# Selective state-space block followed by a group-routed mixture-of-experts layer

A Trainium2 kernel in raw Bass, and a series of changes to it. Each change is traced through the code, then its result is given.

The kernel takes 16 chunks of 512 tokens through a software pipeline: `groups()` walks passes of 16 groups, and each engine's block walks the same list. In one pass different stages handle different chunks: normalization and input projection run ahead, the scan handles the current chunk, and output projection, routing and the experts follow. The tensor engine fills one shared PSUM bank `FP` in the order of `FILLS`, and `bank_free` makes each fill wait until the scalar engine has emptied the previous one. The sync engine moves data between HBM and SBUF, and the vector and Pool engines do the scans and the elementwise work. All order between engines comes from explicit semaphore counts, some of which `Steps` and `filled` compute from names.

## The inputs

The reference program's inputs, by name, type and shape:

~~~text
L0_attn_x: float32 [8, 1024, 256]
L0_attn_norm_w: float32 [256]
L0_attn_in_proj_w: float32 [256, 1024]
L0_attn_conv_w: float32 [512, 1, 4]
L0_attn_conv_b: float32 [512]
L0_attn_A_log: float32 [512, 16]
L0_attn_D: float32 [512]
L0_attn_x_proj_w: float32 [512, 33]
L0_attn_dt_proj_w: float32 [1, 512]
L0_attn_dt_proj_b: float32 [512]
L0_attn_out_proj_w: float32 [512, 256]
L0_ffn_gate_weight: float32 [16, 256]
L0_ffn_e_bias: float32 [16]
L0_ffn_gate_proj: float32 [16, 128, 256]
L0_ffn_up_proj: float32 [16, 128, 256]
L0_ffn_down_proj: float32 [16, 256, 128]
~~~

## The kernel

This version passes the check below. Parts that the changes do not touch are left out, as marked.

~~~python
from contextlib import ExitStack
import numpy as np
import concourse.bass as bass
from concourse import mybir
F32 = mybir.dt.float32
I32 = mybir.dt.int32
ALU = mybir.AluOpType
ACT = mybir.ActivationFunctionType
AX = mybir.AxisListType
P = 128
BATCH, SEQ, DM = (8, 1024, 256)
DI, NS, TAPS = (512, 16, 4)
NE, NG, DE, TOPK, TOPG = (16, 4, 128, 4, 2)
CH = 512
TB = CH // P
KM = DM // P
MT = DI // P
HALVES = SEQ // CH
NC = BATCH * HALVES
SG = 4
CB = P // SG
NSIG = NS // SG
NBETA = P // CB
GPC = MT * NSIG
NGRP = NC * GPC
HIST = TAPS - 1
NH, NTH, NWD = (3, 3, 4)
DVE_CONV = (0, 1)
PE_CONV = (2, 3)
MOFF = 10
LN_EPS, RMS_EPS = (1e-05, 1e-06)
RSQRT_MAGIC = float(1597463007)
assert NSIG == 4 and NBETA == 4 and MT == 4 and NE == GPC and KM == 2 and TB == 4
FILLS = ['b2', 'k2', 'r0', 'r1', 'b3', 'k3', 'z0', 'xp', 'x0', 'x1', 'rt', 'db', 'z1', 'ct', 'z2', 'z3', 'xT0', 'xT1', 'b0', 'b1']
E_FILLS = ('xT0', 'xT1', 'b0', 'b1')
P_FILLS = ('r0', 'r1', 'x0', 'x1', 'rt', 'ct')
FREED_BY = dict(xT0='xT0', xT1='xT1', b0='tap0', b1='tap1', b2='raw2', b3='raw3', k2='tap2', k3='tap3', z0='z0', z1='z1', z2='z2', z3='z3', xp='xd', db='dt', r0='rev0', r1='rev1', x0='x2T0', x1='x2T1', rt='sig', ct='cmT')
def in_e(p):
    return 0 <= p + 2 < NC
def in_f(p):
    return 0 <= p + 1 < NC
def in_p(p):
    return 0 <= p - 1 < NC
def fills_of(p):
    return [f for f in FILLS if (in_e(p) if f in E_FILLS else in_p(p) if f in P_FILLS else in_f(p))]
FILL_NO = {pf: k for k, pf in enumerate([(p, f) for p in range(-2, NC + 1) for f in fills_of(p)])}
FILL_AT = {k: pf for pf, k in FILL_NO.items()}
def rsqrt_names(tag):
    return [f'{tag}_half', f'{tag}_guess'] + [f'{tag}_{s}{n}' for n in range(3) for s in ('a', 'b', 'y')]
class Steps:
    def __init__(self, sem, names):
        self.sem, self.names, self.per = (sem, names, len(names))
        assert len(set(names)) == len(names)
    def at(self, c, name):
        return c * self.per + self.names.index(name) + 1
def sandwich_kernel(nc, x, w_in, w_out, w_gu, w_dn, w_x, w_rt, cols, alog, ebias, consts, sel_dt, out):
    with ExitStack() as ctx:
        def sb(name, shape, dt=F32):
            return ctx.enter_context(nc.sbuf_tensor(name, shape, dt))
        def pb(name):
            return ctx.enter_context(nc.psum_tensor(name, [P, 512], F32))
        def sem(name):
            return ctx.enter_context(nc.semaphore(name))
        def scratch(name, shape):
            return nc.dram_tensor(name, shape, F32, kind='Internal').ap()
# ... lines 66 to 69 left out
        def tokens(t, c):
            return t.rearrange('(c b p) h -> c p b h', b=TB, p=P)[c]
        def channels(t, c):
            return t.rearrange('(c m p) t -> c p m t', m=MT, p=P)[c]
# ... lines 74 to 80 left out
        A = sb('A', [P, GPC * NBETA])
# ... lines 82 to 92 left out
        not_first = Cst[:, P + CB + NG * NG:P + CB + NG * NG + TB * NE]
        to_y = Cst[:, P + CB + NG * NG + TB * NE:]
        xin = sb('xin', [P, TB, DM])
        DX = sb('DX', [P, MT, CH])
        flat = DX[:, :, :].rearrange('p m t -> p (m t)')
        rn = flat[:, 0:TB * DM].rearrange('p (b h) -> p b h', b=TB)
        xT = sb('xT', [P, KM, CH])
        R = flat[:, 0:8 * TB * NE].rearrange('p (k e) -> p k e', k=8)
        my = sb('my', [P, TB, DM])[:, :, :]
        xd = sb('xd', [2 * NS + 1, CH])
        cmT = sb('cmT', [NE, CH])
        XB = sb('XB', [P, MT, HIST + CH])
        dt = XB[:, :, HIST:HIST + CH]
        XC = sb('XC', [P, 2, MT, CH])
        SZ = sb('SZ', [P, 2, MT, CH])
        ln1 = sb('ln1', [P, NC, 2, TB])
        e_s = sb('e_s', [P, 3, TB])
        e_nb = sb('e_nb', [P, TB])
        dtr = sb('dtr', [P, 2, NBETA, CH])
        dxr = sb('dxr', [P, 2, NBETA, CH])
# ... lines 113 to 132 left out
        MY = [pb('MY0'), pb('MY1')]
# ... lines 134 to 153 left out
        ld_cm = [sem(f'ld_cm{k}') for k in range(2)]
        ld_wd = [sem(f'ld_wd{k}') for k in range(NWD)]
        st_dt, st_dx, st_xd, st_cm = (sem(k) for k in ('st_dt', 'st_dx', 'st_xd', 'st_cm'))
        st_out = [sem(f'st_out{k}') for k in range(2)]
        block = ctx.enter_context(nc.Block())
        early = [(Cst, consts), (Cols, cols), (Win, w_in), (A, alog), (Wx, w_x), (SelDt, sel_dt)]
        late = [(Wout, w_out), (Wrt, w_rt), (Ebias, ebias), (Wgu, w_gu)]
        def filled(p, f):
            return FILL_NO[p, f] + 1
        def expert_at(G):
            q = G - GPC - MOFF
            return q if 0 <= q < NC * NE else None
        def groups():
            for p in range(-2, NC + 2):
                for g in range(GPC):
                    yield (p, g, p * GPC + g)
        @block.sync
        def _(sp):
            def load_weights(lot, done):
                for t, src in lot:
                    sp.dma_start(t[tuple((slice(None) for _ in src.shape))], src).then_inc(done, 16)
            def load_xin(c):
                if c > 0:
                    sp.wait_ge(fp_full, filled(c - 3, 'xT1'))
                sp.dma_start(xin[:, :, :], tokens(x, c)).then_inc(ld_xin, 16)
            def load_dt(M):
                if M % MT == 0:
                    sp.wait_ge(st_dt, 16 * (M // MT + 1))
                if M >= 2:
                    sp.wait_ge(s_dA, (M - 1) * NSIG * NBETA)
                src = dt_d.rearrange('(M c b) t -> M c (b t)', b=NBETA, c=CB)[M]
                sp.dma_start(dtr[:, M % 2, :, :].rearrange('p b t -> p (b t)'), src.unsqueeze(1).broadcast_to([CB, SG, NBETA * CH])).then_inc(ld_dt[M % 2], 16)
            def load_dx(M, k):
                if M % MT == 0:
                    sp.wait_ge(st_dx, 16 * (M // MT + 1))
                if M >= 2:
                    sp.wait_ge(s_u, (M - 1) * NSIG)
                src = dx_d.rearrange('(M c k b) t -> M k c (b t)', k=2, b=2, c=CB)[M, k]
                sp.dma_start(dxr[:, M % 2, 2 * k:2 * k + 2, :].rearrange('p b t -> p (b t)'), src.unsqueeze(1).broadcast_to([CB, SG, 2 * CH])).then_inc(ld_dx[2 * (M % 2) + k], 16)
            def load_B(c, s):
                if s == 0:
                    sp.wait_ge(st_xd, 16 * (c + 1))
                if c > 0:
                    sp.wait_ge(s_u, c * GPC - NSIG + s + 1)
                src = bc_d.rearrange('(c k s g) t -> c k s g t', c=NC, k=2, s=NSIG)[c, 0, s]
                sp.dma_start(Bb[:, s, :], src.unsqueeze(0).broadcast_to([CB, SG, CH])).then_inc(ld_B[s], 16)
            def load_C(c, s):
                if c > 0:
                    sp.wait_ge(s_c, c * GPC - NSIG + s + 1)
                src = bc_d.rearrange('(c k s g) t -> c k s g t', c=NC, k=2, s=NSIG)[c, 1, s]
                sp.dma_start(Cb[:, s, :], src.unsqueeze(0).broadcast_to([CB, SG, CH])).then_inc(ld_C[s], 16)
            def load_cm(q):
                if q % NE == 0:
                    sp.wait_ge(st_cm, 16 * (q // NE + 1))
                if q >= 2:
                    sp.wait_ge(m_a, q - 1)
                sp.dma_start(cmb[:, q % 2, :], cm_d[q].partition_broadcast(P)).then_inc(ld_cm[q % 2], 16)
            def load_wd(q):
                if q >= NWD:
                    sp.wait_ge(m_d, q - NWD + 1)
                sp.dma_start(Wdn[:, q % NWD, :], w_dn[:, q % NE, :]).then_inc(ld_wd[q % NWD], 16)
            load_xin(0)
            load_weights(early, ld_w)
            for p, g, G in groups():
                c = p + 1
                q = expert_at(G - 1)
                if q is not None:
                    load_cm(q)
                q = expert_at(G)
                if q is not None:
                    load_wd(q)
                if in_f(p):
                    if g == 8:
                        sp.wait_ge(f_act.sem, f_act.at(c, 'xd'))
                        sp.dma_start(bc_d.rearrange('(c r) t -> c r t', c=NC)[c], xd[0:2 * NS, :]).then_inc(st_xd, 16)
                    if g == 10:
                        sp.wait_ge(f_act.sem, f_act.at(c, 'dt'))
                        sp.dma_start(channels(dt_d, c), dt).then_inc(st_dt, 16)
                    if g == 11:
                        sp.wait_ge(f_dve.sem, f_dve.at(c, 'dx'))
                        sp.dma_start(channels(dx_d, c), DX[:, :, :]).then_inc(st_dx, 16)
                if in_p(p) and g == 10:
                    sp.wait_ge(p_act.sem, p_act.at(p - 1, 'cmT'))
                    sp.dma_start(cm_d.rearrange('(c e) t -> c e t', c=NC)[p - 1], cmT[:, :]).then_inc(st_cm, 16)
                if 0 <= p < NC:
                    M = p * MT
# ... lines 240 to 274 left out
        def _(pe):
            pe.wait_ge(ld_w, 16 * len(early))
            pe.wait_ge(w_dve, 2)
            def bank_free(p, f):
                k = FILL_NO[p, f]
                if k > 0:
                    p0, f0 = FILL_AT[k - 1]
                    if f0 in P_FILLS:
                        pe.wait_ge(p_act.sem, p_act.at(p0 - 1, FREED_BY[f0]))
                    else:
                        pe.wait_ge(f_act.sem, f_act.at(p0 + (2 if f0 in E_FILLS else 1), FREED_BY[f0]))
            def e_turn(p, q):
                c = p + 2
                bank_free(p, f'xT{q}')
                if q == 0:
                    pe.wait_ge(e_act.sem, e_act.at(c, 'xr'))
                for b in range(TB):
                    mm = pe.transpose(FP[:, b * P:(b + 1) * P], xin[:, b, q * P:(q + 1) * P], ident)
                mm.then_inc(fp_full, 1)
            def f_in(p, f):
                c = p + (2 if f in E_FILLS else 1)
                bank_free(p, f)
                if f == 'b0':
                    pe.wait_ge(f_act.sem, f_act.at(c, 'xT1'))
                c0 = (int(f[1]) + (MT if f[0] == 'z' else 0)) * P
                for q in range(KM):
                    mm = pe.matmul(FP[:, :], Win[:, q, c0:c0 + P], xT[:, q, :], start=q == 0, stop=q == KM - 1)
                mm.then_inc(fp_full, 1)
            def f_conv(p, m):
                c = p + 1
# ... lines 305 to 311 left out
            def f_x(p):
                c = p + 1
                bank_free(p, 'xp')
                pe.wait_ge(f_act.sem, f_act.at(c, 'silu_x'))
                for m in range(MT):
                    mm = pe.matmul(FP[0:2 * NS + 1, :], Wx[:, m, :], XC[:, c % 2, m, :], start=m == 0, stop=m == MT - 1)
                mm.then_inc(fp_full, 1)
            def f_dt(p):
                c = p + 1
                bank_free(p, 'db')
                pe.wait_ge(f_act.sem, f_act.at(c, 'xd'))
                pe.matmul(FP[:, :], SelDt[:, :], xd[:, :], start=True, stop=True).then_inc(fp_full, 1)
            def p_out(p, k):
                c = p - 1
# ... lines 326 to 329 left out
                for b in (2 * k, 2 * k + 1):
# ... lines 331 to 333 left out
                    mm = pe.matmul(o, ident, rn[:, b, :], start=False, stop=True)
                mm.then_inc(fp_full, 1)
            def p_turn(p, q):
                c = p - 1
                bank_free(p, f'x{q}')
                if q == 0:
                    pe.wait_ge(p_act.sem, p_act.at(c, 'x2'))
                for b in range(TB):
                    mm = pe.transpose(FP[:, b * P:(b + 1) * P], rn[:, b, q * P:(q + 1) * P], ident)
                mm.then_inc(fp_full, 1)
            def p_route(p):
                c = p - 1
                bank_free(p, 'rt')
                pe.wait_ge(p_act.sem, p_act.at(c, 'x2T1'))
                for b in range(TB):
                    for q in range(KM):
                        mm = pe.matmul(FP[:, b * NE:(b + 1) * NE], x2T[:, c % 2, q, b * P:(b + 1) * P], Wrt[:, q, :], start=q == 0, stop=q == KM - 1)
                mm.then_inc(fp_full, 1)
            def p_comb(p):
                c = p - 1
                bank_free(p, 'ct')
                pe.wait_ge(p_dve.sem, p_dve.at(c, 'comb'))
                for b in range(TB):
                    mm = pe.transpose(FP[0:NE, b * P:(b + 1) * P], comb[:, b * NE:(b + 1) * NE], ident)
                mm.then_inc(fp_full, 1)
            def gate(q):
                c, e = divmod(q, NE)
                if e == 0:
                    pe.wait_ge(p_act.sem, p_act.at(c, 'x2T1'))
                if q >= 1:
                    pe.wait_ge(m_v, q)
                for k in range(KM):
                    mm = pe.matmul(Gp[:, :], Wgu[:, k, e, 0:DE], x2T[:, c % 2, k, :], start=k == 0, stop=k == KM - 1)
                mm.then_inc(m_g, 1)
            def up(q):
                c, e = divmod(q, NE)
                if q >= 1:
                    pe.wait_ge(m_w, q)
                for k in range(KM):
                    mm = pe.matmul(Up[:, :], Wgu[:, k, e, DE:2 * DE], x2T[:, c % 2, k, :], start=k == 0, stop=k == KM - 1)
                mm.then_inc(m_u, 1)
            def down(q):
                c, e = divmod(q, NE)
                pe.wait_ge(m_a, q + 1)
                pe.wait_ge(ld_wd[q % NWD], 16 * (q // NWD + 1))
                if e == 0 and c > 0:
                    pe.wait_ge(z_act.sem, z_act.at(c - 1, 'my'))
                for b in range(TB):
                    mm = pe.matmul(MY[b // 2][:, (b % 2) * DM:(b % 2 + 1) * DM], th[:, q % NTH, b * P:(b + 1) * P], Wdn[:, q % NWD, :], start=e == 0 and b % 2 == 0, stop=e == NE - 1 and b % 2 == 1)
                mm.then_inc(m_d, 1)
            def add_states(G):
                c, m, s = (G // GPC, G // NSIG % MT, G % NSIG)
                if s == 0:
                    if G > 0:
                        pe.wait_ge(y_gate, G // NSIG)
                    pe.wait_ge(f_act.sem, f_act.at(c, 'silu_x'))
                    pe.matmul(Y[:, :], Ddiag[:, m, :], XC[:, c % 2, m, :], start=True, stop=False)
                pe.wait_ge(s_c, G + 1)
                for beta in range(NBETA):
                    mm = pe.matmul(Y[beta * CB:(beta + 1) * CB, :], sel_y, hs[:, G % NH, beta, :], start=False, stop=s == NSIG - 1, tile_position=(0, beta * CB))
                mm.then_inc(s_y, 1)
            for p, g, G in groups():
                F, R_ = (in_f(p), in_p(p))
                q = expert_at(G)
                if p == 1 and g == 2:
                    pe.wait_ge(ld_w2, 16 * len(late))
                if 0 <= G - 2 < NGRP:
                    add_states(G - 2)
                if q is not None:
                    gate(q)
                if q is not None:
                    up(q)
                if F and g in (0, 4, 6, 11):
                    f_in(p, {0: 'b2', 4: 'b3', 6: 'z0', 11: 'z3'}[g])
                if F and g in (1, 5):
                    f_conv(p, PE_CONV[g // 4])
                if F and g == 7:
                    f_x(p)
                if F and g == 9:
                    f_dt(p)
                if R_ and g in (2, 3):
                    p_out(p, g - 2)
                if R_ and g == 8:
                    p_turn(p, 1)
                if R_ and g == 10:
                    p_comb(p)
                if in_e(p) and g == 13:
                    e_turn(p, 0)
                if in_e(p) and g in (14, 15):
                    f_in(p, f'b{g - 14}')
                q = expert_at(G - 2)
                if q is not None:
                    down(q)
                if R_ and g == 7:
                    p_turn(p, 0)
                if R_ and g == 8:
                    p_route(p)
                if F and g in (9, 10):
                    f_in(p, f'z{g - 8}')
                if in_e(p) and g == 13:
                    e_turn(p, 1)
        @block.scalar
        def _(act):
            act.wait_ge(ld_w, 16 * len(early))
            act.activation(A[:, :], A[:, :], ACT.Exp).then_inc(w_act, 1)
            act.wait_ge(w_dve, 2)
            def decay(h):
                G, beta = divmod(h, NBETA)
                M = G // NSIG
                if h % (NSIG * NBETA) == 0:
                    act.wait_ge(ld_dt[M % 2], 16 * (M // 2 + 1))
                if h >= 2:
                    act.wait_ge(s_h, h - 1)
                k = h % (GPC * NBETA)
                act.activation(dA[h % 2][:, :], dtr[:, M % 2, beta, :], ACT.Exp, scale=A[:, k:k + 1]).then_inc(s_dA, 1)
            def tanh(q):
                act.wait_ge(m_g, q + 1)
                if q >= NTH:
                    act.wait_ge(m_d, q - NTH + 1)
                act.activation(th[:, q % NTH, :], Gp[:, :], ACT.Tanh, scale=0.5).then_inc(m_th, 1)
            def sums(x, s):
                for b in range(TB):
                    ins = act.activation(x[:, b, :], x[:, b, :], ACT.Copy, accum_out=s[:, 0, b:b + 1])
                return ins
            def squares(x, s, steps, c, n, waste):
                act.wait_ge(steps.sem, steps.at(c, n))
                act.activation(s[:, 2, :], s[:, 0, :], ACT.Copy, scale=-1.0 / DM).then_inc(steps.sem, 1)
                act.wait_ge(steps.sem, steps.at(c, n) + 1)
                for b in range(TB):
                    ins = act.activation(waste[b], x[:, b, :], ACT.Square, bias=s[:, 2, b:b + 1], accum_out=s[:, 1, b:b + 1])
                return ins
            dx_half = [flat[:, (TB + b) * DM:(TB + b + 1) * DM] for b in range(TB)]
            xb_half = [XB[:, b // 2, HIST + b % 2 * DM:HIST + (b % 2 + 1) * DM] for b in range(TB)]
            def e_sums(c):
                act.wait_ge(ld_xin, 16 * (c + 1))
                sums(xin, e_s).then_inc(e_act.sem, 1)
            def e_squares(c):
                if c >= 2:
                    act.wait_ge(st_dx, 16 * min(c - 1, NC))
                squares(xin, e_s, e_act, c, 'sum', dx_half).then_inc(e_act.sem, 1)
            def e_norm(c):
                act.wait_ge(e_dve.sem, e_dve.at(c, 'nbr'))
                for b in range(TB):
                    ins = act.activation(xin[:, b, :], xin[:, b, :], ACT.Identity, scale=ep_w[:, 1, 2 * TB + b:2 * TB + b + 1], bias=e_nb[:, b:b + 1])
                ins.then_inc(e_act.sem, 1)
            def e_xT(p, q):
                act.wait_ge(fp_full, filled(p, f'xT{q}'))
                act.activation(xT[:, q, :], FP[:, :], ACT.Copy).then_inc(f_act.sem, 1)
            def f_b(p, m):
                c = p + (2 if m in DVE_CONV else 1)
                act.wait_ge(fp_full, filled(p, f'b{m}'))
                if m == 0 and c > 0:
                    act.wait_ge(f_dve.sem, f_dve.at(c - 1, 'dx'))
                    act.wait_ge(st_dt, 16 * c)
                act.activation(XB[:, m, HIST:], FP[:, :], ACT.Copy).then_inc(f_act.sem, 1)
                if m in DVE_CONV:
                    if c >= 2:
                        act.wait_ge(s_y, (c - 2) * GPC + m * NSIG + 1)
                    act.activation(XC[:, c % 2, m, :], FP[:, :], ACT.Identity, scale=conv_w[:, m, HIST:HIST + 1], bias=conv_b[:, m:m + 1]).then_inc(f_act.sem, 1)
            def f_tap(p, m):
                c = p + 1
                act.wait_ge(fp_full, filled(p, f'k{m}'))
                if c >= 2:
                    act.wait_ge(s_y, (c - 2) * GPC + m * NSIG + 1)
                act.activation(XC[:, c % 2, m, :], FP[:, :], ACT.Identity, bias=conv_b[:, m:m + 1]).then_inc(f_act.sem, 1)
            def f_z(p, m):
                c = p + 1
                act.wait_ge(fp_full, filled(p, f'z{m}'))
                act.activation(SZ[:, c % 2, m, :], FP[:, :], ACT.Copy).then_inc(f_act.sem, 1)
            def f_silu(p):
                c = p + 1
                act.wait_ge(f_dve.sem, f_dve.at(c, f'c{HIST - 1}{DVE_CONV[-1]}'))
                act.wait_ge(f_act.sem, f_act.at(c, f'tap{PE_CONV[-1]}'))
                act.activation(XC[:, c % 2, :, :], XC[:, c % 2, :, :], ACT.Silu).then_inc(f_act.sem, 1)
            def f_silu_z(p):
                c = p + 1
                act.wait_ge(f_act.sem, f_act.at(c, 'z3'))
                act.activation(SZ[:, c % 2, :, :], SZ[:, c % 2, :, :], ACT.Silu).then_inc(f_act.sem, 1)
            def f_xd(p):
                c = p + 1
                act.wait_ge(fp_full, filled(p, 'xp'))
                if c > 0:
                    act.wait_ge(st_xd, 16 * c)
                act.activation(xd[:, :], FP[0:2 * NS + 1, :], ACT.Copy).then_inc(f_act.sem, 1)
            def f_softplus(p):
                c = p + 1
                act.wait_ge(fp_full, filled(p, 'db'))
                act.wait_ge(f_dve.sem, f_dve.at(c, 'hist'))
                for m in range(MT):
                    ins = act.activation(dt[:, m, :], FP[:, :], ACT.Softplus, scale=dt_w[:, m:m + 1], bias=dt_b[:, m:m + 1])
                ins.then_inc(f_act.sem, 1)
            def keep_ends(G):
                k = G % GPC * NBETA
                act.wait_ge(s_h, (G + 1) * NBETA)
                act.activation(carry[:, k:k + NBETA], hs[:, G % NH, :, CH - 1], ACT.Copy).then_inc(s_keep, 1)
            def p_xn(p, k):
                c = p - 1
# ... lines 531 to 537 left out
            def p_rev(p, k):
                act.wait_ge(fp_full, filled(p, f'r{k}'))
                for b in (2 * k, 2 * k + 1):
                    ins = act.activation(rn[:, b, :], FP[:, b % 2 * DM:(b % 2 + 1) * DM], ACT.Copy, accum_out=p_s[:, 0, b:b + 1])
                ins.then_inc(p_act.sem, 1)
            def p_squares(p):
                act.wait_ge(e_act.sem, e_act.at(min(p + 2, NC - 1), 'sq'))
                squares(rn, p_s, p_act, p - 1, 'rev1', dx_half).then_inc(p_act.sem, 1)
            def p_sums2(p):
                act.wait_ge(p_dve.sem, p_dve.at(p - 1, 'x1'))
                sums(x1[:, (p - 1) % 2, :, :], b_s).then_inc(p_act.sem, 1)
            def p_squares2(p):
                squares(x1[:, (p - 1) % 2, :, :], b_s, p_act, p - 1, 'sum2', dx_half).then_inc(p_act.sem, 1)
            def p_ro(p):
                c = p - 1
                act.wait_ge(p_dve.sem, p_dve.at(c, 'nb'))
                for b in range(TB):
                    ins = act.activation(rn[:, b, :], rn[:, b, :], ACT.Identity, scale=ep_w[:, 1, b:b + 1], bias=p_nb[:, b:b + 1])
                ins.then_inc(p_act.sem, 1)
            def p_x2(p):
                c = p - 1
                act.wait_ge(p_dve.sem, p_dve.at(c, 'Bnb'))
                for b in range(TB):
                    ins = act.activation(rn[:, b, :], x1[:, c % 2, b, :], ACT.Identity, scale=p_w[:, 1, b:b + 1], bias=p_nb[:, b:b + 1])
                ins.then_inc(p_act.sem, 1)
            def p_x2T(p, k):
                c = p - 1
                act.wait_ge(fp_full, filled(p, f'x{k}'))
                if k == 0 and c >= 2:
                    act.wait_ge(m_u, (c - 1) * NE)
                act.activation(x2T[:, c % 2, k, :], FP[:, :], ACT.Copy).then_inc(p_act.sem, 1)
            def p_sig(p):
                c = p - 1
                act.wait_ge(fp_full, filled(p, 'rt'))
                act.activation(R[:, 0, :], FP[:, 0:TB * NE], ACT.Exp, scale=-1.0).then_inc(p_act.sem, 1)
            def p_cmT(p):
                act.wait_ge(fp_full, filled(p, 'ct'))
                if p >= 2:
                    act.wait_ge(st_cm, 16 * (p - 1))
                act.activation(cmT[:, :], FP[0:NE, :], ACT.Copy).then_inc(p_act.sem, 1)
            def z_my(c):
                p = c + 2
                act.wait_ge(m_d, (c + 1) * NE)
                if c > 0:
                    act.wait_ge(z_dve.sem, z_dve.at(c - 1, 'out'))
                for b in range(TB):
                    ins = act.activation(my[:, b, :], MY[b // 2][:, b % 2 * DM:(b % 2 + 1) * DM], ACT.Copy, accum_out=z_s[:, 0, b:b + 1])
                ins.then_inc(z_act.sem, 1)
            def z_squares(c):
                act.wait_ge(st_dt, 16 * min(c + 4, NC))
                act.wait_ge(f_dve.sem, f_dve.at(min(c + 3, NC - 1), 'dx'))
                squares(my, z_s, z_act, c, 'my', xb_half).then_inc(z_act.sem, 1)
            def z_norm(c):
                act.wait_ge(z_dve.sem, z_dve.at(c, 'nb'))
                for b in range(TB):
                    ins = act.activation(my[:, b, :], my[:, b, :], ACT.Identity, scale=z_w[:, 1, b:b + 1], bias=z_nb[:, b:b + 1])
                ins.then_inc(z_act.sem, 1)
            for p, g, G in groups():
                F, R_ = (in_f(p), in_p(p))
                q = expert_at(G)
                if 0 <= p < NC:
                    decay(G * NBETA + 2)
                    decay(G * NBETA + 3)
                if R_ and g in (3, 4):
                    p_rev(p, g - 3)
                if R_ and g == 4:
                    p_squares(p)
                if R_ and g == 8:
                    p_x2T(p, 0)
                if R_ and g == 9:
                    p_sig(p)
                if F and g in (10, 11):
                    f_z(p, g - 9)
                if in_e(p) and g == 14:
                    e_xT(p, 1)
                if g == 12 and 0 <= p - 2 < NC:
                    z_squares(p - 2)
                if 0 <= G + 1 < NGRP:
                    decay((G + 1) * NBETA)
                    decay((G + 1) * NBETA + 1)
                if q is not None:
                    tanh(q)
                if 0 <= p < NC and p % HALVES < HALVES - 1:
                    keep_ends(G)
                if F and g in (0, 4):
                    f_b(p, 2 + g // 4)
                if F and g in (1, 5):
                    f_tap(p, PE_CONV[g // 4])
                if R_ and g in (0, 1):
                    p_xn(p, g)
                if 0 <= p + 2 < NC and g == 2:
                    e_sums(p + 2)
                if 0 <= p + 2 < NC and g == 3:
                    e_squares(p + 2)
                if R_ and g == 5:
                    p_sums2(p)
                    p_squares2(p)
                if R_ and g == 4:
                    p_ro(p)
                if F and g in (6, 11):
                    f_z(p, {6: 0, 11: 3}[g])
                if F and g == 6:
                    f_silu(p)
                if R_ and g == 6:
                    p_x2(p)
                if F and g == 7:
                    f_xd(p)
                if in_e(p) and g == 7:
                    e_norm(p + 2)
                if R_ and g == 8:
                    p_x2T(p, 1)
                if F and g == 9:
                    f_softplus(p)
                if R_ and g == 10:
                    p_cmT(p)
                if g == 11 and 0 <= p - 2 < NC:
                    z_my(p - 2)
                if g == 12 and 0 <= p - 2 < NC:
                    z_norm(p - 2)
                if F and g == 12:
                    f_silu_z(p)
                if in_e(p) and g == 13:
                    e_xT(p, 0)
                if in_e(p) and g in (14, 15):
                    f_b(p, g - 14)
        @block.gpsimd
        def _(pool):
            def weigh(q):
                pool.wait_ge(m_w, q + 1)
                pool.wait_ge(ld_cm[q % 2], 16 * (q // 2 + 1))
                pool.tensor_tensor(th[:, q % NTH, :], th[:, q % NTH, :], cmb[:, q % 2, :], ALU.mult).then_inc(m_a, 1)
            def read_out(G):
                c, m, s = (G // GPC, G // NSIG % MT, G % NSIG)
                if m == 0:
                    pool.wait_ge(ld_C[s], 16 * (c + 1))
                if c % HALVES < HALVES - 1:
                    pool.wait_ge(s_keep, c // HALVES * GPC + G % GPC + 1)
                else:
                    pool.wait_ge(s_h, (G + 1) * NBETA)
                pool.tensor_tensor(hs[:, G % NH, :, :], hs[:, G % NH, :, :], Cb[:, s, :].unsqueeze(1).broadcast_to([P, NBETA, CH]), ALU.mult).then_inc(s_c, 1)
            for p, g, G in groups():
                if 0 <= G < NGRP:
                    pool.wait_ge(s_u, G + 1)
                q = expert_at(G - 2)
                if q is not None:
                    weigh(q)
                if 0 <= G - 1 < NGRP:
                    read_out(G - 1)
        @block.vector
        def _(dve):
            dve.wait_ge(ld_w, 16 * len(early))
            for q in range(KM):
                dve.tensor_scalar(Win[:, q, :], Win[:, q, :], norm_w[:, q:q + 1], None, ALU.mult)
            for m in range(MT):
# ... lines 692 to 696 left out
            dve.wait_ge(w_act, 1)
            dve.tensor_scalar(A[:, :], A[:, :], -1.0, None, ALU.mult).then_inc(w_dve, 1)
            dve.wait_ge(w_dve, 2)
            def newton(steps, c, tag, w):
                v, y, a = (w[:, 0, :], w[:, 1, :], w[:, 2, :])
                dve.tensor_scalar(a.bitcast(I32), v.bitcast(I32), 1, None, ALU.logical_shift_right).then_inc(steps.sem, 1)
                dve.wait_ge(steps.sem, steps.at(c, f'{tag}_half'))
                dve.tensor_scalar(y.bitcast(I32), a.bitcast(I32), -1.0, RSQRT_MAGIC, ALU.mult, ALU.add).then_inc(steps.sem, 1)
                for n in range(3):
                    dve.wait_ge(steps.sem, steps.at(c, f'{tag}_guess' if n == 0 else f'{tag}_y{n - 1}'))
                    dve.scalar_tensor_tensor(out=a, in0=y, scalar=-0.5, in1=y, op0=ALU.mult, op1=ALU.mult).then_inc(steps.sem, 1)
                    dve.wait_ge(steps.sem, steps.at(c, f'{tag}_a{n}'))
# ... lines 709 to 712 left out
            def variance(steps, s, w):
                dve.tensor_scalar(w[:, 0, 0:TB], s[:, 1, :], 1.0 / DM, LN_EPS, ALU.mult, ALU.add).then_inc(steps.sem, 1)
            def shift(steps, nb, s, w):
                dve.tensor_tensor(nb[:, :], s[:, 2, :], w[:, 1, 0:TB], ALU.mult).then_inc(steps.sem, 1)
            def e_var(c):
                dve.wait_ge(e_act.sem, e_act.at(c, 'sq'))
                if c > 0:
                    dve.wait_ge(e_act.sem, e_act.at(c - 1, 'xr'))
                dve.tensor_scalar(ep_w[:, 0, TB:2 * TB], e_s[:, 1, :], 1.0 / DM, LN_EPS, ALU.mult, ALU.add).then_inc(e_dve.sem, 1)
                dve.tensor_scalar(ep_w[:, 0, 2 * TB:3 * TB], e_s[:, 1, :], (1.0 + RMS_EPS) / DM, LN_EPS * RMS_EPS, ALU.mult, ALU.add).then_inc(e_dve.sem, 1)
            def e_scale(c):
                rs, rr = (ep_w[:, 1, k * TB:(k + 1) * TB] for k in (1, 2))
                dve.tensor_scalar(ln1[:, c, 0, :], rs, 1.0, None, ALU.mult).then_inc(e_dve.sem, 1)
                dve.tensor_tensor(ln1[:, c, 1, :], e_s[:, 2, :], rs, ALU.mult).then_inc(e_dve.sem, 1)
                dve.tensor_tensor(e_nb[:, :], e_s[:, 2, :], rr, ALU.mult).then_inc(e_dve.sem, 1)
            def ep_newton(k, c0, c1):
                newton(n_dve, k, 'r', ep_w[:, :, c0:c1])
# ... lines 730 to 739 left out
            def keep_history(p):
                c = p + 1
                dve.wait_ge(f_dve.sem, f_dve.at(c, f'c{HIST - 1}{DVE_CONV[-1]}'))
                dve.wait_ge(fp_full, filled(p, f'k{PE_CONV[-1]}'))
                if c % HALVES < HALVES - 1:
                    dve.tensor_scalar(XB[:, :, 0:HIST], XB[:, :, CH:CH + HIST], 1.0, None, ALU.mult).then_inc(f_dve.sem, 1)
                else:
                    dve.memset(XB[:, :, 0:HIST], 0.0).then_inc(f_dve.sem, 1)
            def f_dx(p):
                c = p + 1
                dve.wait_ge(f_act.sem, f_act.at(c, 'dt'))
                if in_p(p):
                    dve.wait_ge(p_dve.sem, p_dve.at(p - 1, 'comb'))
                dve.tensor_tensor(DX[:, :, :], dt, XC[:, c % 2, :, :], ALU.mult).then_inc(f_dve.sem, 1)
# ... lines 754 to 763 left out
            def scan(G, beta):
                c, h = (G // GPC, G * NBETA + beta)
                k = G % GPC * NBETA + beta
                if beta == 0:
                    dve.wait_ge(s_u, G + 1)
                first = 0.0
                if c % HALVES:
                    if beta == 0:
                        dve.wait_ge(s_keep, c // HALVES * GPC + G % GPC + 1)
                    first = carry[:, k:k + 1]
                dve.wait_ge(s_dA, h + 1)
                hv = hs[:, G % NH, beta, :]
                dve.tensor_tensor_scan(hv, dA[h % 2][:, :], hv, first, ALU.mult, ALU.add).then_inc(s_h, 1)
            def y_out(G):
                c, m = (G // GPC, G // NSIG % MT)
                dve.wait_ge(s_y, G + 1)
                if m == 0:
                    dve.wait_ge(f_act.sem, f_act.at(c, 'silu_z'))
                dve.tensor_tensor(SZ[:, c % 2, m, :], Y[:, :], SZ[:, c % 2, m, :], ALU.mult).then_inc(y_gate, 1)
            def p_var(p):
                dve.wait_ge(p_act.sem, p_act.at(p - 1, 'sq'))
                variance(p_dve, p_s, ep_w)
            def p_scale(p):
                shift(p_dve, p_nb, p_s, ep_w)
            def p_x1(p):
                c = p - 1
                dve.wait_ge(p_act.sem, p_act.at(c, 'ro'))
                dve.tensor_tensor(x1[:, c % 2, :, :], rn, x1[:, c % 2, :, :], ALU.add).then_inc(p_dve.sem, 1)
            def p_scale2(p):
                c = p - 1
                dve.wait_ge(p_act.sem, p_act.at(c, 'sq2'))
                variance(p_dve, b_s, p_w)
                dve.wait_ge(p_dve.sem, p_dve.at(c, 'Bw1'))
                newton(p_dve, c, 'q', p_w)
                shift(p_dve, p_nb, b_s, p_w)
            NGB = TB * NG
# ... lines 800 to 815 left out
            def route_groups(p):
                c = p - 1
                def done(name):
                    dve.wait_ge(p_dve.sem, p_dve.at(c, name))
                dve.wait_ge(p_act.sem, p_act.at(c, 'sig'))
                dve.tensor_scalar(den, den, 1.0, None, ALU.add).then_inc(p_dve.sem, 1)
                done('den')
                dve.reciprocal(score, den).then_inc(p_dve.sem, 1)
# ... lines 824 to 842 left out
                done('gr')
                dve.tensor_scalar(gm, gr, float(TOPG), None, ALU.is_lt).then_inc(p_dve.sem, 1)
            def route_experts(p):
                c = p - 1
                def done(name):
                    dve.wait_ge(p_dve.sem, p_dve.at(c, name))
                done('gm')
# ... lines 850 to 870 left out
                done('ws')
                dve.tensor_scalar(ws, ws, 1e-20, None, ALU.add).then_inc(p_dve.sem, 1)
                done('we')
                dve.reciprocal(wr, ws).then_inc(p_dve.sem, 1)
                if c > 0:
                    dve.wait_ge(fp_full, filled(p - 1, 'ct'))
                done('wr')
                dve.scalar_tensor_tensor(out=per_b(comb[:, :]), in0=per_b(sel), scalar=0.5, in1=wide(wr), op0=ALU.mult, op1=ALU.mult).then_inc(p_dve.sem, 1)
            def expert_gate(q):
                dve.wait_ge(m_th, q + 1)
                dve.scalar_tensor_tensor(out=th[:, q % NTH, :], in0=th[:, q % NTH, :], scalar=1.0, in1=Gp[:, :], op0=ALU.add, op1=ALU.mult).then_inc(m_v, 1)
            def expert_up(q):
                dve.wait_ge(m_u, q + 1)
                dve.wait_ge(m_v, q + 1)
                dve.tensor_tensor(th[:, q % NTH, :], Up[:, :], th[:, q % NTH, :], ALU.mult).then_inc(m_w, 1)
            def z_scale(c):
                dve.wait_ge(z_act.sem, z_act.at(c, 'sq'))
                variance(z_dve, z_s, z_w)
                dve.wait_ge(z_dve.sem, z_dve.at(c, 'w1'))
                newton(z_dve, c, 'r', z_w)
                shift(z_dve, z_nb, z_s, z_w)
            def z_out(c):
                dve.wait_ge(z_act.sem, z_act.at(c, 'zn'))
                dve.tensor_tensor(x1[:, c % 2, :, :], my, x1[:, c % 2, :, :], ALU.add).then_inc(z_dve.sem, 1)
            for p, g, G in groups():
                F, R_ = (in_f(p), in_p(p))
                S = 0 <= p < NC
                q = expert_at(G - 1)
                if q is not None:
                    expert_gate(q)
                if S:
                    scan(G, 0)
                if q is not None:
                    expert_up(q)
                if S:
                    for beta in range(1, NBETA):
                        scan(G, beta)
                if g != 9 and G % NSIG == 1 and 0 <= G - 2 < NGRP:
                    y_out(G - 2)
                if R_ and g == 5:
                    p_x1(p)
                if F and g in (2, 3):
                    conv(p, g - 2)
                if g == 4 and (R_ or 0 <= p + 2 < NC):
                    c0, c1 = (0 if R_ else TB, 3 * TB if 0 <= p + 2 < NC else TB)
                    if 0 <= p + 2 < NC:
# ... lines 917 to 944 left out
def kernel(**inputs):
# ... lines 946 to 962 left out
    not_first = np.tile((np.arange(NE) > 0).astype(np.float32), TB).reshape(1, -1)
    sel_dt = np.zeros((2 * NS + 1, P), np.float32)
    sel_dt[2 * NS] = 1.0
    arrays = dict(x=np.ascontiguousarray(g['attn_x'].reshape(BATCH * SEQ, DM)), w_in=tiles(w_in), w_out=tiles(w_out), w_gu=tiles(np.concatenate([gate, up], axis=2)), w_dn=np.ascontiguousarray(g['ffn_down_proj'].transpose(2, 0, 1)), w_x=tiles(g['attn_x_proj_w'][:, order]), w_rt=tiles(np.ascontiguousarray(g['ffn_gate_weight'].T)), cols=np.concatenate([conv, col(g['attn_conv_b']), col(g['attn_dt_proj_w']), col(g['attn_dt_proj_b']), col(g['attn_D']), tiles(g['attn_norm_w'].reshape(DM, 1))[:, :, 0]], axis=1), alog=alog, ebias=np.broadcast_to(np.tile(g['ffn_e_bias'], TB), (P, TB * NE)), consts=np.concatenate([eye, np.repeat(np.eye(CB, dtype=np.float32), SG, axis=0), np.broadcast_to(before_g, (P, NG * NG)), np.broadcast_to(not_first, (P, TB * NE)), eye[:, y_order]], axis=1), sel_dt=sel_dt)
    nc = bacc.Bacc('TRN2', target_bir_lowering=False, num_devices=1, dynamic_dma_scratch_size=1024)
    feed, args = ({}, [])
    for name, a in arrays.items():
        a = np.ascontiguousarray(a)
        feed[f'in_{name}'] = a
        args.append(nc.dram_tensor(f'in_{name}', a.shape, mybir.dt.from_np(a.dtype), kind='ExternalInput').ap())
    o = nc.dram_tensor('out_0', (BATCH * SEQ, DM), F32, kind='ExternalOutput').ap()
# ... lines 974 to 977 left out
~~~

## The check

Each version is built for the chip and then run in the instruction-level simulator with its race detector on. The run must end, and the outputs must be finite and agree with the reference within bounds. A version can fail by a data race (a PSUM bank conflict among them), a semaphore race, a deadlock, NaN or inf, wrong values, a read of memory that it has not written, or a refusal by the build. The simulator fills memory that was never written with NaN and refuses most reads of bytes that still belong to an earlier tile.

## Change 1, to the kernel above

~~~diff
--- before.py
+++ after.py
@@ -634,18 +634,16 @@
                     p_squares2(p)
                 if R_ and g == 4:
                     p_ro(p)
-                if F and g in (6, 11):
-                    f_z(p, {6: 0, 11: 3}[g])
+                if F and g in (6, 11, 12):
+                    f_z(p, {6: 0, 11: 2, 12: 3}[g])
                 if F and g == 6:
                     f_silu(p)
                 if R_ and g == 6:
                     p_x2(p)
-                if F and g == 7:
+                if R_ and g == 7:
+                    p_x2T(p, 0)
+                if F and g == 8:
                     f_xd(p)
-                if in_e(p) and g == 7:
-                    e_norm(p + 2)
-                if R_ and g == 8:
-                    p_x2T(p, 1)
                 if F and g == 9:
                     f_softplus(p)
                 if R_ and g == 10:
@@ -654,12 +652,10 @@
                     z_my(p - 2)
                 if g == 12 and 0 <= p - 2 < NC:
                     z_norm(p - 2)
-                if F and g == 12:
+                if F and g == 13:
                     f_silu_z(p)
-                if in_e(p) and g == 13:
-                    e_xT(p, 0)
-                if in_e(p) and g in (14, 15):
-                    f_b(p, g - 14)
+                if 0 <= p + 2 < NC and g == 14:
+                    e_norm(p + 2)
         @block.gpsimd
         def _(pool):
             def weigh(q):
~~~

On the scalar queue the change moves `f_xd`, `f_silu_z`, `e_norm` and z3 later, adds `f_z` for z2 and `p_x2T(p, 0)`, and drops `p_x2T(p, 1)`, `e_xT(p, 0)` and `f_b` for b0/b1. Two things are to be checked: whether `f_act` and `p_act` steps are each issued once in named order, and whether `e_norm` precedes every scalar wait that depends on `e_turn`.

Above the changed lines the scalar loop keeps `f_z(p, g - 9)` at groups 10 and 11, `p_x2T(p, 0)` at group 8 and `e_xT(p, 1)` at group 14. So z2 and `p_x2T(p, 0)` are now issued twice a pass, `p_x2T(p, 1)` never, and xT0, b0 and b1 lose their `f_act` increments. The named steps no longer match the counts.

In pass -2 the scalar queue runs `e_sums(0)` and `e_squares(0)`, three increments of `e_act`. At group 14 `e_xT(-2, 1)` stands before `e_norm(p + 2)`. It awaits `fp_full` at `filled(-2, 'xT1')`, which is 2, since the pass has only the fills xT0, xT1, b0, b1.

The tensor queue issues `e_turn(-2, 0)` first, and that awaits `e_act.at(0, 'xr')`, the fourth increment, made by `e_norm(0)`. `fp_full` stays 0, the scalar queue halts in front of `e_norm(0)`, and both engines wait forever. The missing `e_xT(p, 0)` would also hold `bank_free` for xT1, but that wait lies behind the one where the tensor queue stops.

Verdict: it deadlocks.

Result: the version deadlocked.

~~~text
DeadlockException: Deadlock detected!
simulate(): machine quiescent with 39 timeline(s) still parked — deadlock:
  core 0 I-13503: parked on SemWait { wait: SyncWait { sync_type: semaphore, id: 106, ant_name: Some("s_u"), wait_mode: sem_ge_imm, wait_value: Some(1), wait_reg: None }, receive_overhead_ns: 8 }
  core 0 I-15152: parked on SemWait { wait: SyncWait { sync_type: semaphore, id: 103, ant_name: Some("f_act"), wait_mode: sem_ge_imm, wait_value: Some(4), wait_reg: None }, receive_overhead_ns: 7 }
  core 0 I-15154: parked on DeviceAcquire { device: Engine { engine: DVE, component: WAIT_STAGE }, role: OTHER, parts: DeviceParts { mask: 65535, mode: 0 } }
  core 0 I-15156: parked on DeviceAcquire { device: Engine { engine: DVE, component: WAIT_STAGE }, role: OTHER, parts: DeviceParts { mask: 65535, mode: 0 } }
[cut]
~~~

## Change 2, to the kernel above

~~~diff
--- before.py
+++ after.py
@@ -174,7 +174,7 @@
                     sp.dma_start(t[tuple((slice(None) for _ in src.shape))], src).then_inc(done, 16)
             def load_xin(c):
                 if c > 0:
-                    sp.wait_ge(fp_full, filled(c - 3, 'xT1'))
+                    sp.wait_ge(fp_full, filled(c - 2, 'xT1'))
                 sp.dma_start(xin[:, :, :], tokens(x, c)).then_inc(ld_xin, 16)
             def load_dt(M):
                 if M % MT == 0:
@@ -223,7 +223,7 @@
                 if q is not None:
                     load_wd(q)
                 if in_f(p):
-                    if g == 8:
+                    if g == 9:
                         sp.wait_ge(f_act.sem, f_act.at(c, 'xd'))
                         sp.dma_start(bc_d.rearrange('(c r) t -> c r t', c=NC)[c], xd[0:2 * NS, :]).then_inc(st_xd, 16)
                     if g == 10:
~~~

The change makes `load_xin(c)` wait for the `xT1` fill of pass c - 2 instead of c - 3, and issues the store of `xd` to `bc_d` at group 9 instead of 8. Two things are to be checked: whether the fill `load_xin` awaits can complete before that load, and whether the `bc_d` store precedes in the sync queue every wait that needs its `st_xd` count.

`e_turn(p, q)` transposes chunk c = p + 2, so the fill xT1 of pass c - 2 is the transposition of chunk c itself. Pass -2 makes fills 0 to 3. Pass -1 numbers b2, k2, b3, k3, z0, xp, db, z1, z2, z3, xT0, xT1 as 4 to 15, so `load_xin(1)` awaits `fp_full` at 16.

`e_sums(1)`, at scalar group 2 of pass -1, awaits `ld_xin` at 32, and `load_xin(0)` gave 16. Behind it in the scalar queue stand `f_b(-1, 3)` and `f_tap(-1, 3)`, which empty b3 and k3 from `FP`, and `e_norm(1)`. The fill k3 follows b3 and so awaits `raw3`, the step that frees b3; `fp_full` therefore cannot pass 7, and `e_turn(-1, 0)` awaits the `xr` of `e_norm(1)`. The load waits for the tensor engine, that for the scalar engine, and that for the load.

The `bc_d` store feeds `st_xd` to `load_B` and `f_xd`. For chunk 0 it awaits `f_xd(-1)`, scalar group 7, also behind `e_sums(1)`, so its place cannot open the circle. The kernel deadlocks.

Verdict: it deadlocks.

Result: the version deadlocked.

~~~text
DeadlockException: Deadlock detected!
simulate(): machine quiescent with 17 timeline(s) still parked — deadlock:
  Core 0: ACT waits for SP, SP waits for PE, PE waits for ACT.
  Core 0: ACT is stuck at I-8365 (Activation, kernel.py:456): ld_xin (Sem128) is 16 and must be >= 32. SP I-60 (DMACopy, kernel.py:178) would add 16, but SP is stuck at it; 14 more instructions would add to it.
  Core 0: SP is stuck at I-60 (DMACopy, kernel.py:178): fp_full (Sem105) is 7 and must be >= 16. PE I-2047 (Matmult, kernel.py:310) would add 1, but comes 4 instructions after I-2043, where PE is stuck; 312 more instructions would add to it.
  Core 0: PE is stuck at I-2043 (EventSemaphore, just before kernel.
~~~

## Change 3, to the kernel above

~~~diff
--- before.py
+++ after.py
@@ -24,10 +24,11 @@
 GPC = MT * NSIG
 NGRP = NC * GPC
 HIST = TAPS - 1
-NH, NTH, NWD = (3, 3, 4)
+NH, NTH, NWD = (3, 4, 4)
 DVE_CONV = (0, 1)
 PE_CONV = (2, 3)
 MOFF = 10
+LATE2 = GPC - MOFF
 LN_EPS, RMS_EPS = (1e-05, 1e-06)
 RSQRT_MAGIC = float(1597463007)
 assert NSIG == 4 and NBETA == 4 and MT == 4 and NE == GPC and KM == 2 and TB == 4
@@ -99,8 +100,8 @@
         xT = sb('xT', [P, KM, CH])
         R = flat[:, 0:8 * TB * NE].rearrange('p (k e) -> p k e', k=8)
         my = sb('my', [P, TB, DM])[:, :, :]
-        xd = sb('xd', [2 * NS + 1, CH])
-        cmT = sb('cmT', [NE, CH])
+        xd_cm = sb('xd_cm', [64 + NE, CH])
+        xd, cmT = (xd_cm[0:2 * NS + 1, :], xd_cm[64:64 + NE, :])
         XB = sb('XB', [P, MT, HIST + CH])
         dt = XB[:, :, HIST:HIST + CH]
         XC = sb('XC', [P, 2, MT, CH])
~~~

The change raises `NTH` to 4, defines `LATE2`, and makes `xd` and `cmT` views of one tensor `xd_cm`, at partitions 0 to 32 and 64 to 79. Two things are to be checked: whether every access through `xd` and `cmT` is legal at its start partition and stays disjoint from the other, and whether four `th` slots fit in SBUF and are reused only after their `down`.

`f_xd` writes `xd[:, :]` from `FP[0:2 * NS + 1, :]`, 33 rows starting at partition 0 on both sides. The `SelDt` matmul reads those 33 rows and the `bc_d` store 32 of them. `p_cmT` writes 16 rows at partition 64 from `FP[0:NE, :]` at partition 0. The Trainium skill's SBUF page gives each operand its own start address and the instruction one channel count, so the two starts may differ. The `cm_d` store reads just those 16 rows. Partitions 0 to 32 and 64 to 79 share no byte, and each view is written whole before its reads.

A tensor reserves its bytes on all 128 partitions, so `xd` and `cmT` took 2,048 bytes each per partition, and `xd_cm` takes 2,048 in all. A `th` slot is TB * P = 512 fp32 elements, 2,048 bytes, so the fourth slot uses exactly what was released.

`tanh(q)` awaits `m_d` at q - 3, the count after `down(q - 4)`. That call read slot q % 4 last: `m_th`, `m_v`, `m_w` and `m_a` order the slot's other users before it.

Verdict: it passes the check.

Result: the version passed the check.

## Change 4, to the kernel above

~~~diff
--- before.py
+++ after.py
@@ -480,15 +480,15 @@
                 act.wait_ge(fp_full, filled(p, f'xT{q}'))
                 act.activation(xT[:, q, :], FP[:, :], ACT.Copy).then_inc(f_act.sem, 1)
             def f_b(p, m):
-                c = p + (2 if m in DVE_CONV else 1)
+                c = p + 1
                 act.wait_ge(fp_full, filled(p, f'b{m}'))
                 if m == 0 and c > 0:
                     act.wait_ge(f_dve.sem, f_dve.at(c - 1, 'dx'))
                     act.wait_ge(st_dt, 16 * c)
                 act.activation(XB[:, m, HIST:], FP[:, :], ACT.Copy).then_inc(f_act.sem, 1)
                 if m in DVE_CONV:
-                    if c >= 2:
-                        act.wait_ge(s_y, (c - 2) * GPC + m * NSIG + 1)
+                    if m == DVE_CONV[0] and c >= 2:
+                        act.wait_ge(s_y, (c - 1) * GPC)
                     act.activation(XC[:, c % 2, m, :], FP[:, :], ACT.Identity, scale=conv_w[:, m, HIST:HIST + 1], bias=conv_b[:, m:m + 1]).then_inc(f_act.sem, 1)
             def f_tap(p, m):
                 c = p + 1
~~~

The change makes `f_b` use c = p + 1 for every m, and replaces its per-m `s_y` wait with one wait, at m = 0, for `(c - 1) * GPC`. Two things are to be checked: whether `XC[:, c % 2, m, :]` is the half belonging to the chunk in `FP`, with its earlier readers finished, and whether the `dx` and `st_dt` waits cover the last `dt` held in `XB`.

`f_in` takes c = p + 2 for b0 and b1, so `FP` holds chunk p + 2 when `f_b` reads it at groups 14 and 15. In pass -2 that is chunk 0, but the new c is -1 and `c % 2` is 1, so m = 0 and 1 of chunk 0 go to half 1 of `XC`. In pass -1 `f_tap` writes m = 2 and 3 of half 0. `f_silu(-1)`, with c = 0, then reads `XC[:, c % 2, :, :]`, all four m of half 0. The accumulation of history taps by `conv` at groups 2 and 3 before it meets unwritten bytes at m = 0 and 1. The `s_y` wait is skipped here, since c is below 2.

`dt` is a view of `XB`, filled for chunk 0 by `f_softplus(-1)` at group 9. `f_b(-1, 0)` at group 14 now has c = 0, skips the `dx` and `st_dt` waits and overwrites that `dt` unordered. This second fault stands behind `f_silu(-1)`, group 6 of the same scalar queue, so the read of unwritten `XC` is met first.

Verdict: it reads memory that it has not written, or goes out of bounds.

Result: the version read memory that it had not written, or went out of bounds.

~~~text
RuntimeError: Attempt to read data for sbuf tensor XC (id: 26) accessed memory that's uninitialized
~~~
